# A change to a kernel

A Trainium2 kernel in raw Bass. Each change is traced through the code before it is run; then its result is given, and at the end why.

## The inputs

From the reference program:

~~~python
kernel_name = 'mk_seq_preln_d1_jaxref_r4_e22d92'
~~~

The reference program's inputs, by name, type and shape:

~~~text
L0_attn_x: float32 [4, 2048, 256]
L0_attn_mask: int32 [4, 512]
L0_attn_Wq: float32 [256, 256]
L0_attn_bq: float32 [256]
L0_attn_Wk: float32 [256, 256]
L0_attn_bk: float32 [256]
L0_attn_Wv: float32 [256, 256]
L0_attn_bv: float32 [256]
L0_attn_Wo: float32 [256, 256]
L0_attn_bo: float32 [256]
L0_ffn_router_w: float32 [8, 256]
L0_ffn_w1: float32 [8, 512, 256]
L0_ffn_b1: float32 [8, 512]
L0_ffn_w2: float32 [8, 256, 512]
L0_ffn_b2: float32 [8, 256]
~~~

## The kernel

This version passes the check below. Parts that the changes do not touch are left out, as marked.

~~~python
import math
from contextlib import ExitStack
import concourse.bass as bass
from concourse import mybir
F32, F16, BF16 = mybir.dt.float32, mybir.dt.float16, mybir.dt.bfloat16
I32, U32 = mybir.dt.int32, mybir.dt.uint32
ACT = mybir.ActivationFunctionType
ALU = mybir.AluOpType
AX = mybir.AxisListType
P = 128
B, S, D = 4, 2048, 256
H, HD = 16, 16
E, F = 8, 512
T = B * S
C = 128
STEPS = S // C
KC = D // P
VC = HD + 1
HC = H // KC
PAIRS = H // 2
STACK = 3 * 2 * HD
FC = F // P
MT = 256
CAP = T + MT
NT = (2 * T + E * (MT - 1)) // MT
DUMMY = E * CAP
ROWS = DUMMY + E * MT
ROW = D + 4
TOKEN, PROB1, PROB2, FIRST = range(D, ROW)
WS = 16.0
QS = 0.5
EPS = 1e-5
DEN_EPS = 1e-6 * QS * QS
C_IDENT, C_IOTA8, C_CAPS, C_TRI8, C_TILES = 0, 128, 136, 144, 208
C_POW, C_LN, C_PAD, C_TOKEN, C_END = 280, 284, 285, 287, 287 + STEPS * B
H_TRI, H_ONES, H_END = 0, 128, 256
B_IDENT, B_MASK, B_BLOCK, B_END = 0, P, P + C, P + C + KC * HC * VC
def constants():
# ... lines 39 to 56 left out
    b[:, B_BLOCK:] = np.tile(np.repeat(p[:, None] // HD == np.arange(HC), VC, axis=1), (1, KC))
    return f, h, b
def build(nc, x, wqkvo, bqk, bv, bo, rw, w1, b1, w2, b2, cf, ch, cb, out):
    qk_dram = nc.dram_tensor("qk_parts", (2, 2, 4, P, B * C), F16, kind="Internal").ap()
    xg_dram = nc.dram_tensor("expert_in", (ROWS, ROW), F32, kind="Internal").ap()
    x_steps = x.rearrange("(b i p) d -> i p b d", b=B, p=C)
    out_steps = out[0:T].rearrange("(b i p) d -> i p b d", b=B, p=C)
    with ExitStack() as ctx:
        def sem(name):
            return ctx.enter_context(nc.semaphore(name))
        def sb(name, shape, dt, where=ctx):
            return where.enter_context(nc.sbuf_tensor(name, shape, dt))
        def ps(name):
            return ctx.enter_context(nc.psum_tensor(name, [P, 512], F32))
# ... lines 71 to 74 left out
        cbs = sb("cbs", [P, B_END], BF16)
        b1s = sb("b1s", [P, E * FC], F32)
        table = sb("table", [1, 2, NT], I32)
        tile_expert = sb("tile_expert", [P, NT], F32)
        pads = sb("pads", [P, 2, ROW], F32)
        att = ExitStack()
        kst = sb("kst", [P, 2, PAIRS, B * C], F16, att)
        qst = sb("qst", [P, 2, PAIRS, 2, B * C], F16, att)
        ahl = sb("ahl", [P, 2, 2, H * C], F16, att)
        vhl = sb("vhl", [P, 2, 2, B, H * VC], F16, att)
        v = sb("v", [P, 2, B, H, VC], F32, att)
        qf = sb("qf", [P, 2, 2, B * C], F32, att)
        kf = sb("kf", [P, 2, B * C], F32, att)
        qkhl = sb("qkhl", [P, 2, 4, B * C], F16, att)
        bqks = sb("bqks", [P, 4], F32, att)
        negb = sb("negb", [P, 4], F32, att)
        linb = sb("linb", [P, 4], F32, att)
        bvs = sb("bvs", [P, D], F32, att)
        bos = sb("bos", [P, D], F32, att)
# ... lines 94 to 102 left out
        st2 = sb("st2", [P, B, 6], F32, att)
        mv2 = sb("mv2", [P, B, 2], F32, att)
        ve2 = sb("ve2", [P, B], F32, att)
        rs2 = sb("rs2", [P, B], F32, att)
        xn = sb("xn", [P, B, D], F32, att)
        xT = sb("xT", [P, 2, KC, B * C], F16, att)
        et = sb("et", [P, 2, B * C], F32, att)
        lt = sb("lt", [P, 2, B * C], F32, att)
        kn = sb("kn", [P, B, D], F32, att)
        state = sb("state", [P, B, KC, HC * VC], F32, att)
        ut = sb("ut", [P, KC * HC * VC], F32, att)
        rden = sb("rden", [P, 2, H], F32, att)
        at = sb("at", [P, D], F32, att)
        aT = sb("aT", [P, 2, KC, C], F16, att)
        x1 = sb("x1", [P, B, D], F32, att)
        xn2 = sb("xn2", [P, 2, B, ROW], F32, att)
        xn2T = sb("xn2T", [P, 2, KC, C], F32, att)
        lg = sb("lg", [P, B, E], F32, att)
        mx = sb("mx", [P, B, 8], F32, att)
        ix = sb("ix", [P, B, 8], U32, att)
        ixf = sb("ixf", [P, B, 2], F32, att)
        pd = sb("pd", [P, 2, B], F32, att)
# ... lines 125 to 153 left out
        row_token = sb("row_token", [P, NT, 2], I32, moe)
        to_token = sb("to_token", [P, 2, 2], I32, moe)
        moe.close()
        pF = [ps("pF0"), ps("pF1")]
        pS = [ps("pS0"), ps("pS1")]
        pO = ps("pO")
        pA = ps("pA")
        pU = ps("pU")
        pR = ps("pR")
        ident = cfs[:, C_IDENT:C_IDENT + P]
        block_mask = cbs[:, B_BLOCK:B_END]
        ident16 = cbs[:, B_IDENT:B_IDENT + P]
        mask16 = cbs[:, B_MASK:B_MASK + C].unsqueeze(1).to_broadcast([P, 4, C])
        route_bank = lambda c, b: [pR, pS[0], pS[1], pF[0]][b] if c == STEPS + 1 else pR
        LOGITS, POS = KC * C, KC * C + B * E
        consts_in = sem("consts_in")
        cf_in = sem("cf_in")
        CONSTS = 16 * 7
        passed = {nc.vector.engine: sem("passed_dve"), nc.gpsimd.engine: sem("passed_pool")}
# ... lines 173 to 184 left out
        ln2_st, ln2_mv, ln2_ve, ln2_rs = sem("ln2_st"), sem("ln2_mv"), sem("ln2_ve"), sem("ln2_rs")
        xn_done, xr_in, xr_done = sem("xn_done"), sem("xr_in"), sem("xr_done")
        xT_ps, xT_hi, xT_lo = sem("xT_ps"), sem("xT_hi"), sem("xT_lo")
        qk_ps, qk_neg, qk_lin, qk_f = sem("qk_ps"), sem("qk_neg"), sem("qk_lin"), sem("qk_f")
        qk_hi, qk_lo, qk_out = sem("qk_hi"), sem("qk_lo"), sem("qk_out")
        stack_in = [sem("stack_in0"), sem("stack_in1")]
        v_ps, v_done, v_hi, v_lo = sem("v_ps"), sem("v_done"), sem("v_hi"), sem("v_lo")
        kn_ps, kn_done = sem("kn_ps"), sem("kn_done")
        sc_ps, sc_hi, sc_lo = sem("sc_ps"), sem("sc_hi"), sem("sc_lo")
        o_ps, den_add, den_rec, at_done = sem("o_ps"), sem("den_add"), sem("den_rec"), sem("at_done")
        u_ps, ut_done, state_new = sem("u_ps"), sem("ut_done"), sem("state_new")
        aT_ps, aT_hi, aT_lo, wo_ps = sem("aT_ps"), sem("aT_hi"), sem("aT_lo"), sem("wo_ps")
        x1_done, x1_out = sem("x1_done"), sem("x1_out")
        xn2_done, xn2T_ps, xn2T_done, lg_ps = sem("xn2_done"), sem("xn2T_ps"), sem("xn2T_done"), sem("lg_ps")
        rt = sem("rt")
        top_gap, top_exp = sem("top_gap"), sem("top_exp")
        cnt_done, carry_done, pos_ps = sem("cnt_done"), sem("carry_done"), sem("pos_ps")
        slot_done = sem("slot_done")
        scat_out = [sem("scat_out0"), sem("scat_out1")]
        tot_ps, tail_done, tail_out, tab = sem("tot_ps"), sem("tail_done"), sem("tail_out"), sem("tab")
        TAB = 14
        RT = 11
        def front_of(j, c):
            return 2 * j + c, j + c // 2
        LOOP0, LOOP1 = 5, 15
        END = STEPS + 3
        def iterations(engine, body):
            body(0, 0)
            body(0, 1, back=False)
            body(0, 1, front=False)
            for c in range(2, LOOP0):
                body(0, c)
            with engine.Fori(0, (LOOP1 - LOOP0) // 2) as j:
                for c in (LOOP0, LOOP0 + 1):
                    body(j, c)
            for c in range(LOOP1, END):
                body(0, c)
        def real(j, c):
            return not isinstance(j, int) or 0 <= c < STEPS
# ... lines 224 to 235 left out
        def tiles(engine, body, first=-2):
            for c in range(first, 2):
                body(0, c)
            with engine.Fori(0, (NT - 5) // 2) as j:
                for c in (2, 3):
                    body(j, c)
            for c in range(2 + (NT - 5) // 2 * 2, NT):
                body(0, c)
        def is_tile(j, c):
            return not isinstance(j, int) or 0 <= c < NT
        def feature_rows(m, par):
            return qf[:, par, m] if m < 2 else kf[:, m - 2]
        def carry_wait(engine):
            engine.sem_inc(passed[engine.engine], 1)
# ... lines 250 to 320 left out
            def load(j, c):
                t, th = front_of(j, c)
                if not is_tile(j, c):
                    return
                row = sp.value_load(table[0:1, 0, bass.ds(t, 1)], min_val=0, max_val=ROWS - MT)
                if c >= 2:
                    sp.wait_ge(gt_ps, t - 1)
                    sp.wait_ge(meta, t - 1)
                sp.dma_start(xg[:, c % 2], xg_dram[bass.ds(row, MT), :].rearrange("(s p) d -> p s d", p=P)).then_inc(xg_in[c % 2], 16)
            tiles(sp, load, 0)
        @block.tensor
        def _(pe):
            def split3(out, lhs, rhs, n, first=True):
                terms = [(a, b_, k) for a, b_ in ((0, 0), (0, 1), (1, 0)) for k in range(n)]
                for t, (a, b_, k) in enumerate(terms):
                    mm = nc.tensor.matmul(out, lhs(a, k), rhs(b_, k), start=(t == 0), stop=(t == len(terms) - 1))
                return mm
            def body(j, c, front=True, back=True):
# ... lines 339 to 346 left out
                def x_transposes(k):
                    if k == 0:
                        pe.wait_ge(xn_done, 4 * i + 4)
                    if c >= 1:
                        pe.wait_ge(v_done, 2 * i - 1 + k)
                    for b in range(B):
                        mm = nc.tensor.transpose(pF[k][:, b * C:(b + 1) * C], xn[:, b, k * P:(k + 1) * P], ident)
                    mm.then_inc(xT_ps, 1)
                def project(m):
                    if m == 0:
                        pe.wait_ge(xT_lo, 2 * i + 2)
                    if m >= 2:
                        pe.wait_ge(qk_lin, 4 * i + m - 1)
                    w, k0 = m // 2, (m % 2) * P
                    if c == 0 and m % 2 == 0:
                        pe.wait_ge(wsplit_lo, w + 1)
                    split3(pF[m % 2][:], lambda a, k: was[:, a, w, k, k0:k0 + P], lambda a, k: xT[:, a, k], KC).then_inc(qk_ps, 1)
                def values(n):
                    pe.wait_ge(qk_lin, 4 * i + 3 + n)
                    if c == 0 and n == 0:
                        pe.wait_ge(wsplit_lo, 4)
                    for b in (2 * n, 2 * n + 1):
                        mm = split3(pF[n][:, (b % 2) * D:(b % 2 + 1) * D], lambda a, k: xT[:, a, k, b * C:(b + 1) * C],
                                    lambda a, k: was[:, a, 2, k], KC)
                    mm.then_inc(v_ps, 1)
                def k_rows(n):
                    if n == 0:
                        pe.wait_ge(qk_f, 4 * s + 4)
                        if not first_s:
                            pe.wait_ge(ut_done, 4 * s)
                    else:
                        pe.wait_ge(kn_done, 2 * s + 1)
                    for b in (2 * n, 2 * n + 1):
                        for k in range(KC):
                            c0 = (b % 2) * D + k * P
                            mm = nc.tensor.transpose(pU[:, c0:c0 + P], kf[:, k, b * C:(b + 1) * C], ident)
                    mm.then_inc(kn_ps, 1)
                def scores(b, n):
                    g = 16 * s + 4 * b + n
                    if b == n == 0:
                        pe.wait_ge(stack_in[sp_], 144 * (j + (c - 1) // 2 + 1))
                    if not (first_s and 4 * b + n < 2):
                        pe.wait_ge(sc_lo, g - 1)
                    o = pS[n % 2]
                    nc.tensor.matmul(o[:], ident16, mask16, start=True, stop=False, skip_group_check=True)
                    for e in range(2):
                        pr = 2 * n + e
                        mm = nc.tensor.matmul(o[:, e * 2 * C:(e + 1) * 2 * C], kst[0:STACK, sp_, pr, b * C:(b + 1) * C],
                                              qst[0:STACK, sp_, pr, :, b * C:(b + 1) * C], start=False, stop=(e == 1),
                                              skip_group_check=True)
                    mm.then_inc(sc_ps, 1)
                def attend(b):
                    g = 4 * s + b
                    if first_s:
                        pe.wait_ge(zero_set, 1)
                    else:
                        pe.wait_ge(state_new, 4 * s - 3 + b)
                    if not (first_s and b == 0):
                        pe.wait_ge(at_done, g)
                    for k in range(KC):
                        nc.tensor.matmul(pO[:, k * HC * VC:(k + 1) * HC * VC], qf[:, sp_, k, b * C:(b + 1) * C], state[:, b, k],
                                         start=(k == 0), stop=False, skip_group_check=True)
                    pe.wait_ge(sc_lo, 4 * g + 4)
                    pe.wait_ge(v_lo, s + 1)
                    for h in range(H):
                        for a, b_ in ((0, 0), (0, 1), (1, 0)):
                            mm = nc.tensor.matmul(pO[:, h * VC:(h + 1) * VC], ahl[:, b % 2, a, h * C:(h + 1) * C],
                                                  vhl[:, sp_, b_, b, h * VC:(h + 1) * VC], start=False,
                                                  stop=(h == H - 1 and a == 1), skip_group_check=True)
                    mm.then_inc(o_ps, 1)
                    pe.wait_ge(kn_done, 2 * s + 2)
                    if not (first_s and b == 0):
                        pe.wait_ge(ut_done, g)
                    for k in range(KC):
                        mm = nc.tensor.matmul(pU[:, k * HC * VC:(k + 1) * HC * VC], kn[:, b, k * P:(k + 1) * P],
                                              v[:, sp_, b, k * HC:(k + 1) * HC].rearrange("p h c -> p (h c)"), start=True, stop=True)
                    mm.then_inc(u_ps, 1)
                def out_transpose(s, b):
                    g = 4 * s + b
                    pe.wait_ge(at_done, g + 1)
                    for k in range(KC):
                        mm = nc.tensor.transpose(pA[:, k * C:(k + 1) * C], at[:, k * P:(k + 1) * P], ident)
                    mm.then_inc(aT_ps, 1)
                def out_project(s, b):
                    g = 4 * s + b
                    pe.wait_ge(aT_lo, g + 1)
                    if not (first_s and b == 0):
                        pe.wait_ge(x1_done, g)
                    split3(pA[:, D:2 * D], lambda a, k: aT[:, a, k], lambda a, k: was[:, a, 3, k], KC).then_inc(wo_ps, 1)
                def route_transpose(b):
                    g = 4 * r + b
                    pe.wait_ge(xn2_done, g + 1)
                    if b == 0 and not first_r:
                        pe.wait_ge(slot_done, r)
                    for k in range(KC):
                        mm = nc.tensor.transpose(route_bank(c, b)[:, k * C:(k + 1) * C], xn2[:, c % 2, b, k * P:(k + 1) * P], ident)
                    mm.then_inc(xn2T_ps, 1)
                def route_logits(b):
                    g = 4 * r + b
                    pe.wait_ge(xn2T_done, g + 1)
                    for k in range(KC):
                        mm = nc.tensor.matmul(pR[:, LOGITS + b * E:LOGITS + (b + 1) * E], xn2T[:, b % 2, k], rws[:, k],
                                              start=(k == 0), stop=(k == KC - 1))
                    mm.then_inc(lg_ps, 1)
                def route_positions():
                    pe.wait_ge(cnt_done, q + 1)
# ... lines 453 to 463 left out
                    nc.tensor.matmul(o, chs[:, H_ONES:H_ONES + P], carry[:].unsqueeze(1).to_broadcast([P, B, E]), start=False,
                                     stop=True, skip_group_check=True).then_inc(pos_ps, 1)
                if fr:
                    x_transposes(0)
# ... lines 468 to 505 left out
                    project(3)
                if bk:
                    out_transpose(s, 0)
                    scores(1, 2)
                if ro:
                    route_transpose(0)
                if bk:
                    scores(1, 3)
                    out_project(s, 0)
                    scores(2, 0)
                if ro:
                    route_logits(0)
                    route_transpose(1)
                if bk:
                    attend(1)
                    scores(2, 1)
                if ro:
                    route_logits(1)
                    route_transpose(2)
                if fr:
                    values(0)
                if bk:
                    out_transpose(s, 1)
                    scores(2, 2)
# ... lines 530 to 553 left out
            pe.wait_ge(slot_done, STEPS)
            nc.tensor.matmul(pR[:, 0:E], chs[:, H_ONES:H_ONES + P], carry[:], start=True, stop=True).then_inc(tot_ps, 1)
            def tile(j, c):
                t, th = front_of(j, c)
# ... lines 558 to 571 left out
                def turn():
                    pe.wait_ge(xg_in[c % 2], 16 * (j + (c + 2) // 2 + 1))
                    if c + 2 >= 2:
                        pe.wait_ge(gt_lo, t + 1)
                    for k in range(KC):
                        for s in range(MT // P):
                            mm = nc.tensor.transpose(rows_T[c % 2][:, k * MT + s * P:k * MT + (s + 1) * P],
                                                     xg[:, c % 2, s, k * P:(k + 1) * P], ident)
                    mm.then_inc(gt_ps, 1)
                def second_layer():
                    e = pe.value_load(table[0:1, 1, bass.ds(t, 1)], min_val=0, max_val=E - 1)
                    pe.wait_ge(g_lo, t + 1)
                    if c == 0:
                        pe.wait_ge(w2_lo, W2Q)
                    if c >= 2:
                        pe.wait_ge(y_done, t - 1)
                    for s in range(MT // P):
                        mm = split3(y_bank[c % 2][:, s * D:(s + 1) * D], lambda a, f: ghl[:, c % 2, a, f, s * P:(s + 1) * P],
                                    lambda a, f: w2s[:, a, bass.ds(e, 1), f].rearrange("p e d -> p (e d)"), FC)
                    mm.then_inc(y_ps, 1)
                if is_tile(j, c + 1):
                    hidden_layer()
# ... lines 594 to 600 left out
        def _(act):
            raw = kst[:].bitcast(F32).rearrange("p a b c -> p (a b c)")[:, 0:4 * KC * D]
            act.dma_start(cbs[:], cb).then_inc(consts_in, 16)
            act.dma_start(raw.rearrange("p (w n) -> p w n", w=4 * KC),
                          wqkvo.rearrange("w (k p) n -> p (w k) n", p=P)).then_inc(raw_in, 16)
            def normalise(i, half, first=False):
                if half == 0:
                    act.wait_ge(x_in, 16 * i + 16)
                    act.wait_ge(ln1_sh, i + 1)
                    if not first:
                        act.wait_ge(xT_ps, 2 * i)
                for b in (2 * half, 2 * half + 1):
                    nc.scalar.activation(xn[:, b], xs[:, b], ACT.Identity, bias=sh1[:, b:b + 1], scale=rs1[:, b:b + 1]).then_inc(xn_done, 1)
# ... lines 614 to 621 left out
            def body(j, c, front=True, back=True):
# ... lines 623 to 629 left out
                def kn_rows(n):
                    act.wait_ge(kn_ps, 2 * s + 1 + n)
                    if c >= 2:
                        act.wait_ge(u_ps, 4 * s)
                    nc.scalar.activation(kn[:, 2 * n:2 * n + 2].rearrange("p b d -> p (b d)"), pU[:], ACT.Copy).then_inc(kn_done, 1)
                def score_hi(b, n):
                    g = 16 * s + 4 * b + n
                    act.wait_ge(sc_ps, g + 1)
                    if n == 0 and not (c == 1 and b < 2):
                        act.wait_ge(o_ps, 4 * s + b - 1)
                    nc.scalar.activation(ahl[:, b % 2, 0, n * 4 * C:(n + 1) * 4 * C], pS[n % 2][:], ACT.Relu).then_inc(sc_hi, 1)
                def x_hi(k):
                    act.wait_ge(xT_ps, 2 * i + k + 1)
                    if c >= 1:
                        act.wait_ge(v_ps, 2 * i)
                    nc.scalar.activation(xT[:, 0, k], pF[k][:], ACT.Copy).then_inc(xT_hi, 1)
                def feature_in(m):
                    act.wait_ge(qk_ps, 4 * i + m + 1)
                    if not (c == 0 and m < 2):
                        act.wait_ge(qk_f, 4 * i + m - 1)
                    e_, l_ = et[:, m % 2], lt[:, m % 2]
                    nc.scalar.activation(e_, pF[m % 2][:], ACT.Relu, bias=negb[:, m:m + 1], scale=-1.0 / WS).then_inc(qk_neg, 1)
                    nc.scalar.activation(l_, pF[m % 2][:], ACT.Relu, bias=linb[:, m:m + 1], scale=QS / WS).then_inc(qk_lin, 1)
                def feature_exp(m):
                    e_ = et[:, m % 2]
                    act.wait_ge(qk_neg, 8 * i + 2 * m + 1)
                    nc.scalar.activation(e_, e_, ACT.Exp, bias=cfs[:, C_LN:C_LN + 1], scale=-1.0).then_inc(qk_neg, 1)
                def feature(m):
                    feature_in(m)
                    feature_exp(m)
                def qk_high(m):
                    act.wait_ge(qk_f, 4 * i + m + 1)
                    if c >= 1:
                        act.wait_ge(qk_out, 16 * i)
                    nc.scalar.activation(qkhl[:, 0, m], feature_rows(m, par), ACT.Copy).then_inc(qk_hi, 1)
                def v_high():
                    act.wait_ge(v_done, 2 * i + 2)
                    if c >= 2:
                        act.wait_ge(o_ps, 4 * (i - 1))
                    nc.scalar.activation(vhl[:, par, 0].rearrange("p b n -> p (b n)"),
                                         v[:, par].rearrange("p b h c -> p (b h c)"), ACT.Copy).then_inc(v_hi, 1)
                def row_copy(b):
                    g = 4 * r + b
                    act.wait_ge(xn2T_ps, g + 1)
                    if not (c == 2 and b < 2):
                        act.wait_ge(lg_ps, g - 1)
                    nc.scalar.activation(xn2T[:, b % 2].rearrange("p k n -> p (k n)"), route_bank(c, b)[:, 0:KC * C],
                                         ACT.Copy).then_inc(xn2T_done, 1)
                def out_hi(s, b):
                    g = 4 * s + b
                    act.wait_ge(aT_ps, g + 1)
                    nc.scalar.activation(aT[:, 0].rearrange("p k n -> p (k n)"), pA[:, 0:KC * C], ACT.Copy).then_inc(aT_hi, 1)
                def w1_high():
                    act.wait_ge(w1_in, 16 * i + 16)
                    nc.scalar.activation(w1s[:, 0, bass.ds(i, 1)].rearrange("p i f -> p (i f)"), w1raw[:], ACT.Copy,
                                         scale=WS).then_inc(w1_hi, 1)
# ... lines 686 to 713 left out
                    kn_rows(1)
                if fr:
                    qk_high(0)
                if bk:
                    score_hi(1, 0)
                if fr:
                    feature(2)
                    qk_high(1)
                if bk:
                    score_hi(1, 1)
                if bk:
                    out_hi(s, 0)
                    score_hi(1, 2)
                if ro:
                    row_copy(0)
                if bk:
                    score_hi(1, 3)
                if fr:
                    feature(3)
                    qk_high(2)
                if bk:
                    score_hi(2, 0)
                if ro:
                    row_copy(1)
                if fr:
                    qk_high(3)
                if bk:
                    score_hi(2, 1)
                if ro:
                    row_copy(2)
                if bk:
                    out_hi(s, 1)
                    score_hi(2, 2)
                if ro:
                    row_copy(3)
                if bk:
                    score_hi(2, 3)
                if bk:
                    score_hi(3, 0)
                    score_hi(3, 1)
                if nx:
                    normalise(i + 1, 0)
                if bk:
                    score_hi(3, 2)
                    out_hi(s, 2)
                    score_hi(3, 3)
                if nx:
                    normalise(i + 1, 1)
                if fr:
                    v_high()
                if fr and c < 2:
                    w1_high()
            def w2_high(n):
                act.wait_ge(w2_in[n], 16)
                nc.scalar.activation(w2s[:, 0, n * W2E:(n + 1) * W2E].rearrange("p e f d -> p (e f d)"),
                                     w2raw[:, n * W2E:(n + 1) * W2E].rearrange("p e f d -> p (e f d)"), ACT.Copy,
                                     scale=WS).then_inc(w2_hi, 1)
            iterations(act, body)
            for n in range(2, W2Q):
                w2_high(n)
            def tile(j, c):
                t, _ = front_of(j, c)
                if is_tile(j, c + 1):
# ... lines 777 to 780 left out
                    for f in range(FC):
                        act.wait_ge(h_ps, 2 * t + 3 + f // 2)
                        nc.scalar.activation(g[:, p1, f], hidden[p1][f // 2][:, (f % 2) * MT:(f % 2 + 1) * MT], ACT.Gelu,
                                             bias=b1s[:, bass.ds(e * FC + f, 1)], scale=1.0 / WS).then_inc(gelu, 1)
                if is_tile(j, c + 2):
                    act.wait_ge(gt_ps, t + 3)
                    if c + 2 >= 2:
                        act.wait_ge(h_ps, 2 * t + 2)
                    nc.scalar.activation(gT[:, c % 2, 0], rows_T[c % 2][:], ACT.Copy).then_inc(gt_hi, 1)
                if is_tile(j, c + 1):
                    act.wait_ge(gelu, 4 * t + 8)
                    if c + 1 >= 2:
                        act.wait_ge(y_ps, t)
                    nc.scalar.activation(ghl[:, p1, 0].rearrange("p f n -> p (f n)"), g[:, p1].rearrange("p f n -> p (f n)"),
                                         ACT.Copy).then_inc(g_hi, 1)
            act.wait_ge(tab, TAB)
            tiles(act, tile)
        @block.vector
        def _(dve):
            V = nc.vector
            V.memset(state[:].rearrange("p a b c -> p (a b c)"), 0.0).then_inc(zero_set, 1)
            V.memset(carry[:], 0.0).then_inc(zero_set, 1)
            for par in range(2):
                V.memset(v[:, par].rearrange("p b h c -> p (b h) c")[:, :, HD:VC], 1.0).then_inc(ones_set, 1)
            def norm_moments(i, st, mv, ve, sems):
                dve.wait_ge(sems[0], 4 * i + 4)
                carry_wait(dve)
                for b in range(B):
                    V.bn_aggr(mv[:, b], st[:, b]).then_inc(sems[1], 1)
                dve.wait_ge(sems[1], 4 * i + 4)
                V.tensor_scalar(ve[:], mv[:, :, 1], EPS, None, ALU.add).then_inc(sems[2], 1)
            def stats2(s, b):
                dve.wait_ge(x1_done, 4 * s + b + 1)
                V.bn_stats(st2[:, b], x1[:, b]).then_inc(ln2_st, 1)
            def norm1_stats(i):
                dve.wait_ge(x_in, 16 * i + 16)
                for b in range(B):
                    V.bn_stats(st1[:, b], xs[:, b]).then_inc(ln1_st, 1)
            def norm1_shift(i, first=False):
                dve.wait_ge(ln1_rs, i + 1)
                if not first:
                    dve.wait_ge(xn_done, 4 * i)
                V.scalar_tensor_tensor(sh1[:], mv1[:, :, 0], -1.0, rs1[:], ALU.mult, ALU.mult).then_inc(ln1_sh, 1)
            def body(j, c, front=True, back=True):
# ... lines 825 to 830 left out
                par, sp_, rp, qp = c % 2, (c - 1) % 2, c % 2, (c - 3) % 2
                def score_lo(b, n):
                    dve.wait_ge(sc_hi, 16 * s + 4 * b + n + 1)
                    cols = slice(n * 4 * C, (n + 1) * 4 * C)
                    V.scalar_tensor_tensor(ahl[:, b % 2, 1, cols], pS[n % 2][:], 0.0, ahl[:, b % 2, 0, cols], ALU.max,
                                           ALU.subtract).then_inc(sc_lo, 1)
                def x_lo(k):
                    dve.wait_ge(xT_hi, 2 * i + k + 1)
                    V.tensor_tensor(xT[:, 1, k], pF[k][:], xT[:, 0, k], ALU.subtract).then_inc(xT_lo, 1)
                def norm2_apply(half):
                    if half == 0:
                        dve.wait_ge(ln2_rs, r + 1)
                        if c >= 4:
                            dve.wait_ge(scat_out[rp], 128 * rh)
                    for b in (2 * half, 2 * half + 1):
                        V.tensor_scalar(xn2[:, rp, b, 0:D], x1[:, b], mv2[:, b, 0:1], rs2[:, b:b + 1], ALU.subtract,
                                        ALU.mult).then_inc(xn2_done, 1)
                def attention(b):
                    g = 4 * s + b
                    dve.wait_ge(o_ps, g + 1)
                    o = pO[:, 0:H * VC].rearrange("p (h c) -> p h c", c=VC)
                    V.tensor_scalar(rden[:, 0], o[:, :, HD], DEN_EPS, None, ALU.add).then_inc(den_add, 1)
                    dve.wait_ge(den_add, g + 1)
                    V.reciprocal(rden[:, 1], rden[:, 0]).then_inc(den_rec, 1)
                    dve.wait_ge(den_rec, g + 1)
                    if not (c == 1 and b == 0):
                        dve.wait_ge(aT_ps, g)
                    V.tensor_tensor(at[:].rearrange("p (h c) -> p h c", c=HD), o[:, :, 0:HD],
                                    rden[:, 1].unsqueeze(2).to_broadcast([P, H, HD]), ALU.mult).then_inc(at_done, 1)
                def state_part(b):
                    g = 4 * s + b
                    dve.wait_ge(u_ps, g + 1)
                    if not (c == 1 and b == 0):
                        dve.wait_ge(state_new, g)
                    V.tensor_tensor(ut[:], pU[:, 0:KC * HC * VC], block_mask, ALU.mult).then_inc(ut_done, 1)
                def out_lo(s, b):
                    g = 4 * s + b
                    dve.wait_ge(aT_hi, g + 1)
                    V.tensor_tensor(aT[:, 1].rearrange("p k n -> p (k n)"), pA[:, 0:KC * C], aT[:, 0].rearrange("p k n -> p (k n)"),
                                    ALU.subtract).then_inc(aT_lo, 1)
                def residual(s, b, buffer):
                    g = 4 * s + b
                    dve.wait_ge(wo_ps, g + 1)
                    if b == 0:
                        dve.wait_ge(xr_done, s + 1)
                        if c >= 2:
                            dve.wait_ge(x1_out, 16 * s)
                            dve.wait_ge(xn2_done, 4 * s)
                    V.scalar_tensor_tensor(x1[:, b], pA[:, D:2 * D], 1.0 / WS, xr[:, buffer, b], ALU.mult, ALU.add).then_inc(x1_done, 1)
                    stats2(s, b)
                def values(n):
                    dve.wait_ge(v_ps, 2 * i + 1 + n)
                    if c >= 2 and n == 0:
                        dve.wait_ge(u_ps, 4 * (i - 1))
                    V.scalar_tensor_tensor(v[:, par, 2 * n:2 * n + 2, :, 0:HD],
                                           pF[n][:].rearrange("p (b h c) -> p b h c", b=2, h=H), 1.0 / WS,
                                           bvs[:].rearrange("p (h c) -> p h c", h=H).unsqueeze(1).to_broadcast([P, 2, H, HD]),
                                           ALU.mult, ALU.add).then_inc(v_done, 1)
                links = [0]
                def link(step, ins):
                    links[0] = links[0] % RT + 1
                    ins.then_inc(rt, 1)
                    dve.wait_ge(rt, RT * step + links[0])
                def router():
# ... lines 895 to 902 left out
                    for b in range(B):
                        ins = V.max_index(ix[:, b], mx[:, b], lg[:, b])
                    V.tensor_tensor(pd[:, 0], mx[:, :, 1], mx[:, :, 0], ALU.subtract).then_inc(top_gap, 1)
                    link(r, ins)
                    link(r, V.tensor_copy(ixf[:], ix[:, :, 0:2]))
                    link(r, V.tensor_tensor(oh[:].rearrange("p b t e -> p (b t) e"),
                                            cfs[:, C_IOTA8:C_IOTA8 + E].unsqueeze(1).to_broadcast([P, 2 * B, E]),
                                            ixf[:].rearrange("p b t -> p (b t)").unsqueeze(2).to_broadcast([P, 2 * B, E]), ALU.is_equal))
                    V.tensor_tensor(cnt[:], oh[:, :, 0], oh[:, :, 1], ALU.add).then_inc(cnt_done, 1)
                def row_data():
                    links[0] = 5
                    V.tensor_copy(token_col[:, qp, :, TOKEN], cfs[:, bass.ds(q * B + C_TOKEN, B)])
                    V.tensor_copy(xn2[:, qp, :, FIRST], ixf[:, :, 0])
                    dve.wait_ge(top_exp, q + 1)
                    link(q, V.tensor_scalar(pd[:, 0], pd[:, 1], 1.0, None, ALU.add))
                    link(q, V.reciprocal(pd[:, 0], pd[:, 0]))
                    V.tensor_copy(xn2[:, qp, :, PROB1], pd[:, 0])
                    V.tensor_tensor(xn2[:, qp, :, PROB2], pd[:, 0], pd[:, 1], ALU.mult)
                def router_slots():
                    dve.wait_ge(pos_ps, q + 1)
                    caps = cfs[:, C_CAPS:C_CAPS + E].unsqueeze(1).to_broadcast([P, B, E])
                    link(q, V.tensor_tensor(pos[:], pR[:, POS:POS + B * E].rearrange("p (b e) -> p b e", b=B), caps, ALU.add))
                    link(q, V.tensor_tensor(sel[:], oh[:], pos[:].unsqueeze(2).to_broadcast([P, B, 2, E]), ALU.mult))
                    link(q, V.tensor_reduce(slf[:], sel[:].rearrange("p b t e -> p (b t) e"), AX.X, ALU.add))
                    if c >= 5:
                        dve.wait_ge(scat_out[qp], 128 * qh)
                    V.tensor_copy(cur[:, qp], slf[:]).then_inc(slot_done, 1)
                    with nc.allow_low_precision("counts up to 128 are exact in float16"):
                        link(q, V.tensor_reduce(ctmp[:], cnt[:].rearrange("p b e -> p e b"), AX.X, ALU.add))
                        V.tensor_tensor(carry[:], carry[:], ctmp[:], ALU.add).then_inc(carry_done, 1)
                    assert links[0] == RT, links
                def w1_low():
                    dve.wait_ge(w1_hi, i + 1)
                    V.scalar_tensor_tensor(w1s[:, 1, bass.ds(i, 1)].rearrange("p i f -> p (i f)"), w1raw[:], WS,
                                           w1s[:, 0, bass.ds(i, 1)].rearrange("p i f -> p (i f)"), ALU.mult, ALU.subtract).then_inc(w1_lo, 1)
                if fr:
                    x_lo(0)
# ... lines 940 to 945 left out
                if ro:
                    out_lo(r, 3)
                if ro:
                    residual(r, 2, c % 2)
                if bk:
                    score_lo(0, 1)
                if sc:
                    row_data()
                    router_slots()
                if fr and c >= 2:
                    w1_low()
                if bk:
                    score_lo(0, 2)
                if ro:
                    residual(r, 3, c % 2)
                    norm_moments(r, st2, mv2, ve2, (ln2_st, ln2_mv, ln2_ve))
                if bk:
                    score_lo(0, 3)
                    score_lo(1, 0)
                if bk:
                    attention(0)
                    state_part(0)
                if ro:
                    norm2_apply(0)
                if bk:
                    score_lo(1, 1)
                    out_lo(s, 0)
                    score_lo(1, 2)
                if ro:
# ... lines 975 to 978 left out
                if bk:
                    score_lo(1, 3)
                    residual(s, 0, sp_)
                    score_lo(2, 0)
                if nx:
                    norm1_stats(i + 1)
                if bk:
                    attention(1)
                    state_part(1)
                if nx:
                    norm_moments(i + 1, st1, mv1, ve1, (ln1_st, ln1_mv, ln1_ve))
                if bk:
                    score_lo(2, 1)
                if fr:
                    values(0)
                if bk:
                    out_lo(s, 1)
                    score_lo(2, 2)
                    score_lo(2, 3)
                    residual(s, 1, sp_)
                if nx:
                    norm1_shift(i + 1)
                if bk:
                    score_lo(3, 0)
                    score_lo(3, 1)
                    attention(2)
                    state_part(2)
                    score_lo(3, 2)
                    out_lo(s, 2)
# ... lines 1008 to 1024 left out
            dve.wait_ge(consts_in, CONSTS)
            V.tensor_scalar(negb[:], bqks[:], -1.0, None, ALU.mult).then_inc(bias_prep, 1)
            V.tensor_scalar(linb[:], bqks[:], QS, None, ALU.mult).then_inc(bias_prep, 1)
            raw = kst[:].bitcast(F32).rearrange("p a b c -> p (a b c)")[:, 0:4 * KC * D].rearrange("p (w k n) -> p w k n", w=4, k=KC)
            def attention_weight(w):
                dve.wait_ge(wsplit_hi, w + 1)
                V.scalar_tensor_tensor(was[:, 1, w], raw[:, w], WS, was[:, 0, w], ALU.mult, ALU.subtract).then_inc(wsplit_lo, 1)
            attention_weight(0)
            V.memset(pads[:].rearrange("p s d -> p (s d)"), 0.0)
            def w2_low(n):
                dve.wait_ge(w2_hi, n + 1)
                lot = lambda x: x.rearrange("p e f d -> p (e f d)")
                V.scalar_tensor_tensor(lot(w2s[:, 1, n * W2E:(n + 1) * W2E]), lot(w2raw[:, n * W2E:(n + 1) * W2E]), WS,
                                       lot(w2s[:, 0, n * W2E:(n + 1) * W2E]), ALU.mult, ALU.subtract).then_inc(w2_lo, 1)
            iterations(dve, body)
            done = [0]
            def chain(ins):
                done[0] += 1
                ins.then_inc(tab, 1)
                dve.wait_ge(tab, done[0])
            dve.wait_ge(tot_ps, 1)
            caps = cfs[:, C_CAPS:C_CAPS + E]
            chain(V.tensor_copy(tiles_f[:, 0], pR[:, 0:E]))
            V.tensor_tensor(tails_i[:], tiles_f[0:1, 0], caps[0:1], ALU.add).then_inc(tail_done, 1)
            chain(V.tensor_scalar(tiles_i[:], tiles_f[:, 0], float(MT - 1), None, ALU.add))
            chain(V.tensor_scalar(tiles_i[:], tiles_i[:], int(math.log2(MT)), None, ALU.logical_shift_right))
# ... lines 1051 to 1069 left out
            def tile(j, c):
# ... lines 1071 to 1092 left out
                if is_tile(j, c):
# ... lines 1094 to 1099 left out
                    V.scalar_tensor_tensor(yt[:, c % 2], y_bank[c % 2][:].rearrange("p (s d) -> p s d", s=2), 1.0 / WS,
                                           b2s[:, bass.ds(e, 1)].to_broadcast([P, 2, D]), ALU.mult, ALU.add).then_inc(y_biased, 1)
                    dve.wait_ge(y_biased, t + 1)
                    for s in range(MT // P):
                        weight = row_prob[:, bass.ds(t, 1), s:s + 1].rearrange("p t s -> p (t s)")
                        V.tensor_scalar(yt[:, c % 2, s], yt[:, c % 2, s], weight, None, ALU.mult).then_inc(y_done, 1)
            tiles(dve, tile)
        @block.gpsimd
        def _(pool):
            G = nc.gpsimd
            pool.wait_ge(cf_in, 16)
            def rstd(i, ve, rs, made, done):
                pool.wait_ge(made, i + 1)
                G.tensor_tensor(rs[:], ve[:], cfs[:, C_POW:C_POW + B], ALU.pow).then_inc(done, 1)
            def add_bo(i, c):
                pool.wait_ge(xr_in, 16 * i + 16)
                G.tensor_tensor(xr[:, c % 2], xr[:, c % 2], bos[:].unsqueeze(1).to_broadcast([P, B, D]), ALU.add).then_inc(xr_done, 1)
            def body(j, c, front=True, back=True):
                i, _ = front_of(j, c)
# ... lines 1119 to 1124 left out
                def feature(m):
                    pool.wait_ge(qk_neg, 8 * i + 2 * m + 2)
                    pool.wait_ge(qk_lin, 4 * i + m + 1)
                    if c >= 2 and m == 0:
                        pool.wait_ge(o_ps, 4 * (i - 1))
                    if c >= 1 and m == 2:
                        pool.wait_ge(kn_ps, 2 * i)
                    G.tensor_tensor(feature_rows(m, par), et[:, m % 2], lt[:, m % 2], ALU.add).then_inc(qk_f, 1)
                def low(m):
                    pool.wait_ge(qk_hi, 4 * i + m + 1)
                    G.tensor_tensor(qkhl[:, 1, m], feature_rows(m, par), qkhl[:, 0, m], ALU.subtract).then_inc(qk_lo, 1)
                def state_add(b):
                    g = 4 * s + b
                    pool.wait_ge(ut_done, g + 1)
                    pool.wait_ge(o_ps, g + 1)
                    sb_ = state[:, b].rearrange("p k n -> p (k n)")
                    G.tensor_tensor(sb_, sb_, ut[:], ALU.add).then_inc(state_new, 1)
                def scatter(b):
                    if b == 0:
                        pool.wait_ge(slot_done, q + 1)
                        carry_wait(pool)
                    for t in range(2):
                        G.indirect_dma_start(xg_dram, bass.IndirectOffsetOnAxis(ap=cur[:, qp, 2 * b + t:2 * b + t + 1], axis=0),
                                             xn2[:, qp, b], None).then_inc(scat_out[qp], 16)
                def v_low():
                    pool.wait_ge(v_hi, i + 1)
                    G.tensor_tensor(vhl[:, par, 1].rearrange("p b n -> p (b n)"), v[:, par].rearrange("p b h c -> p (b h c)"),
                                    vhl[:, par, 0].rearrange("p b n -> p (b n)"), ALU.subtract).then_inc(v_lo, 1)
                if nx and c < 2:
                    rstd(i + 1, ve1, rs1, ln1_ve, ln1_rs)
                if fr:
                    feature(0)
                if ro:
                    rstd(r, ve2, rs2, ln2_ve, ln2_rs)
                if fr:
                    feature(1)
                    low(0)
# ... lines 1162 to 1214 left out
def kernel(**inputs):
# ... lines 1216 to 1237 left out
    for name, val in data.items():
        arrays[name] = np.ascontiguousarray(val)
        args.append(nc.dram_tensor(name, arrays[name].shape, mybir.dt.from_np(arrays[name].dtype), kind="ExternalInput").ap())
    args.append(nc.dram_tensor("out", (T + MT, D), F32, kind="ExternalOutput").ap())
# ... lines 1242 to 1245 left out
~~~

## The check

Each version is built for the chip and then run in the instruction-level simulator with its race detector on. The run must end, and the outputs must be finite and agree with the reference within bounds. A version can fail by a data race, a semaphore race, a deadlock, NaN or inf, wrong values, a read of memory that it has not written, or a refusal by the build. The simulator fills memory that was never written with NaN and refuses most reads of bytes that still belong to an earlier tile.

## Change 1, to the kernel above

~~~diff
--- before.py
+++ after.py
@@ -16,6 +16,8 @@
 STEPS = S // C
 KC = D // P
 VC = HD + 1
+VW = VC + HD
+WIDE = H - 1
 HC = H // KC
 PAIRS = H // 2
 STACK = 3 * 2 * HD
@@ -81,7 +83,7 @@
         kst = sb("kst", [P, 2, PAIRS, B * C], F16, att)
         qst = sb("qst", [P, 2, PAIRS, 2, B * C], F16, att)
         ahl = sb("ahl", [P, 2, 2, H * C], F16, att)
-        vhl = sb("vhl", [P, 2, 2, B, H * VC], F16, att)
+        vhl = sb("vhl", [P, 2, B, H, VW], F16, att)
         v = sb("v", [P, 2, B, H, VC], F32, att)
         qf = sb("qf", [P, 2, 2, B * C], F32, att)
         kf = sb("kf", [P, 2, B * C], F32, att)
@@ -112,6 +114,7 @@
         state = sb("state", [P, B, KC, HC * VC], F32, att)
         ut = sb("ut", [P, KC * HC * VC], F32, att)
         rden = sb("rden", [P, 2, H], F32, att)
+        low_sums = sb("low_sums", [P, WIDE, HD], F32, att)
         at = sb("at", [P, D], F32, att)
         aT = sb("aT", [P, 2, KC, C], F16, att)
         x1 = sb("x1", [P, B, D], F32, att)
@@ -160,6 +163,8 @@
         pA = ps("pA")
         pU = ps("pU")
         pR = ps("pR")
+        heads = bass.AP(pO, 0, [list(pO[:].ap[0]), [VW, H], [1, VC]])
+        heads_low = pO[:, 0:WIDE * VW].rearrange("p (h c) -> p h c", c=VW)[:, :, VC:VW]
         ident = cfs[:, C_IDENT:C_IDENT + P]
         block_mask = cbs[:, B_BLOCK:B_END]
         ident16 = cbs[:, B_IDENT:B_IDENT + P]
@@ -191,7 +196,7 @@
         v_ps, v_done, v_hi, v_lo = sem("v_ps"), sem("v_done"), sem("v_hi"), sem("v_lo")
         kn_ps, kn_done = sem("kn_ps"), sem("kn_done")
         sc_ps, sc_hi, sc_lo = sem("sc_ps"), sem("sc_hi"), sem("sc_lo")
-        o_ps, den_add, den_rec, at_done = sem("o_ps"), sem("den_add"), sem("den_rec"), sem("at_done")
+        o_ps, o_low, o_sum, den_add, den_rec, at_done = sem("o_ps"), sem("o_low"), sem("o_sum"), sem("den_add"), sem("den_rec"), sem("at_done")
         u_ps, ut_done, state_new = sem("u_ps"), sem("ut_done"), sem("state_new")
         aT_ps, aT_hi, aT_lo, wo_ps = sem("aT_ps"), sem("aT_hi"), sem("aT_lo"), sem("wo_ps")
         x1_done, x1_out = sem("x1_done"), sem("x1_out")
@@ -404,15 +409,21 @@
                     if not (first_s and b == 0):
                         pe.wait_ge(at_done, g)
                     for k in range(KC):
-                        nc.tensor.matmul(pO[:, k * HC * VC:(k + 1) * HC * VC], qf[:, sp_, k, b * C:(b + 1) * C], state[:, b, k],
+                        nc.tensor.matmul(heads[:, k * HC:(k + 1) * HC], qf[:, sp_, k, b * C:(b + 1) * C],
+                                         state[:, b, k].rearrange("p (h c) -> p h c", c=VC),
                                          start=(k == 0), stop=False, skip_group_check=True)
                     pe.wait_ge(sc_lo, 4 * g + 4)
                     pe.wait_ge(v_lo, s + 1)
                     for h in range(H):
-                        for a, b_ in ((0, 0), (0, 1), (1, 0)):
-                            mm = nc.tensor.matmul(pO[:, h * VC:(h + 1) * VC], ahl[:, b % 2, a, h * C:(h + 1) * C],
-                                                  vhl[:, sp_, b_, b, h * VC:(h + 1) * VC], start=False,
-                                                  stop=(h == H - 1 and a == 1), skip_group_check=True)
+                        high, low = (ahl[:, b % 2, a, h * C:(h + 1) * C] for a in range(2))
+                        width = VW if h < WIDE else VC
+                        nc.tensor.matmul(pO[:, h * VW:h * VW + width], high, vhl[:, sp_, b, h, 0:width], start=False,
+                                         stop=False, skip_group_check=True)
+                        if h >= WIDE:
+                            nc.tensor.matmul(pO[:, h * VW:h * VW + HD], high, vhl[:, sp_, b, h, VC:VW], start=False,
+                                             stop=False, skip_group_check=True)
+                        mm = nc.tensor.matmul(pO[:, h * VW:h * VW + VC], low, vhl[:, sp_, b, h, 0:VC], start=False,
+                                              stop=(h == H - 1), skip_group_check=True)
                     mm.then_inc(o_ps, 1)
                     pe.wait_ge(kn_done, 2 * s + 2)
                     if not (first_s and b == 0):
@@ -512,11 +523,11 @@
                 if bk:
                     scores(1, 3)
                     out_project(s, 0)
-                    scores(2, 0)
                 if ro:
                     route_logits(0)
                     route_transpose(1)
                 if bk:
+                    scores(2, 0)
                     attend(1)
                     scores(2, 1)
                 if ro:
@@ -638,6 +649,12 @@
                     if n == 0 and not (c == 1 and b < 2):
                         act.wait_ge(o_ps, 4 * s + b - 1)
                     nc.scalar.activation(ahl[:, b % 2, 0, n * 4 * C:(n + 1) * 4 * C], pS[n % 2][:], ACT.Relu).then_inc(sc_hi, 1)
+                def low_copy(b):
+                    g = 4 * s + b
+                    act.wait_ge(o_ps, g + 1)
+                    if not (c == 1 and b == 0):
+                        act.wait_ge(o_sum, g)
+                    nc.scalar.activation(low_sums[:], heads_low, ACT.Copy).then_inc(o_low, 1)
                 def x_hi(k):
                     act.wait_ge(xT_ps, 2 * i + k + 1)
                     if c >= 1:
@@ -666,8 +683,8 @@
                     act.wait_ge(v_done, 2 * i + 2)
                     if c >= 2:
                         act.wait_ge(o_ps, 4 * (i - 1))
-                    nc.scalar.activation(vhl[:, par, 0].rearrange("p b n -> p (b n)"),
-                                         v[:, par].rearrange("p b h c -> p (b h c)"), ACT.Copy).then_inc(v_hi, 1)
+                    nc.scalar.activation(vhl[:, par, :, :, 0:VC].rearrange("p b h c -> p (b h) c"),
+                                         v[:, par].rearrange("p b h c -> p (b h) c"), ACT.Copy).then_inc(v_hi, 1)
                 def row_copy(b):
                     g = 4 * r + b
                     act.wait_ge(xn2T_ps, g + 1)
@@ -720,8 +737,8 @@
                     feature(2)
                     qk_high(1)
                 if bk:
+                    low_copy(0)
                     score_hi(1, 1)
-                if bk:
                     out_hi(s, 0)
                     score_hi(1, 2)
                 if ro:
@@ -738,6 +755,7 @@
                 if fr:
                     qk_high(3)
                 if bk:
+                    low_copy(1)
                     score_hi(2, 1)
                 if ro:
                     row_copy(2)
@@ -751,6 +769,7 @@
                 if bk:
                     score_hi(3, 0)
                     score_hi(3, 1)
+                    low_copy(2)
                 if nx:
                     normalise(i + 1, 0)
                 if bk:
@@ -763,6 +782,8 @@
                     v_high()
                 if fr and c < 2:
                     w1_high()
+                if bk:
+                    low_copy(3)
             def w2_high(n):
                 act.wait_ge(w2_in[n], 16)
                 nc.scalar.activation(w2s[:, 0, n * W2E:(n + 1) * W2E].rearrange("p e f d -> p (e f d)"),
@@ -847,15 +868,16 @@
                                         ALU.mult).then_inc(xn2_done, 1)
                 def attention(b):
                     g = 4 * s + b
-                    dve.wait_ge(o_ps, g + 1)
-                    o = pO[:, 0:H * VC].rearrange("p (h c) -> p h c", c=VC)
-                    V.tensor_scalar(rden[:, 0], o[:, :, HD], DEN_EPS, None, ALU.add).then_inc(den_add, 1)
+                    dve.wait_ge(o_low, g + 1)
+                    V.tensor_scalar(rden[:, 0], heads[:, :, HD], DEN_EPS, None, ALU.add).then_inc(den_add, 1)
                     dve.wait_ge(den_add, g + 1)
                     V.reciprocal(rden[:, 1], rden[:, 0]).then_inc(den_rec, 1)
+                    V.tensor_tensor(heads[:, 0:WIDE, 0:HD], heads[:, 0:WIDE, 0:HD], low_sums[:], ALU.add).then_inc(o_sum, 1)
                     dve.wait_ge(den_rec, g + 1)
+                    dve.wait_ge(o_sum, g + 1)
                     if not (c == 1 and b == 0):
                         dve.wait_ge(aT_ps, g)
-                    V.tensor_tensor(at[:].rearrange("p (h c) -> p h c", c=HD), o[:, :, 0:HD],
+                    V.tensor_tensor(at[:].rearrange("p (h c) -> p h c", c=HD), heads[:, :, 0:HD],
                                     rden[:, 1].unsqueeze(2).to_broadcast([P, H, HD]), ALU.mult).then_inc(at_done, 1)
                 def state_part(b):
                     g = 4 * s + b
@@ -952,16 +974,16 @@
                 if sc:
                     row_data()
                     router_slots()
+                if bk:
+                    score_lo(0, 2)
+                if ro:
+                    residual(r, 3, c % 2)
+                    norm_moments(r, st2, mv2, ve2, (ln2_st, ln2_mv, ln2_ve))
+                if bk:
+                    score_lo(0, 3)
+                    score_lo(1, 0)
                 if fr and c >= 2:
                     w1_low()
-                if bk:
-                    score_lo(0, 2)
-                if ro:
-                    residual(r, 3, c % 2)
-                    norm_moments(r, st2, mv2, ve2, (ln2_st, ln2_mv, ln2_ve))
-                if bk:
-                    score_lo(0, 3)
-                    score_lo(1, 0)
                 if bk:
                     attention(0)
                     state_part(0)
@@ -985,16 +1007,16 @@
                 if bk:
                     attention(1)
                     state_part(1)
+                    score_lo(2, 1)
                 if nx:
                     norm_moments(i + 1, st1, mv1, ve1, (ln1_st, ln1_mv, ln1_ve))
-                if bk:
-                    score_lo(2, 1)
-                if fr:
-                    values(0)
                 if bk:
                     out_lo(s, 1)
                     score_lo(2, 2)
                     score_lo(2, 3)
+                if fr:
+                    values(0)
+                if bk:
                     residual(s, 1, sp_)
                 if nx:
                     norm1_shift(i + 1)
@@ -1148,8 +1170,9 @@
                                              xn2[:, qp, b], None).then_inc(scat_out[qp], 16)
                 def v_low():
                     pool.wait_ge(v_hi, i + 1)
-                    G.tensor_tensor(vhl[:, par, 1].rearrange("p b n -> p (b n)"), v[:, par].rearrange("p b h c -> p (b h c)"),
-                                    vhl[:, par, 0].rearrange("p b n -> p (b n)"), ALU.subtract).then_inc(v_lo, 1)
+                    parts = vhl[:, par].rearrange("p b h c -> p (b h) c")
+                    G.tensor_tensor(parts[:, :, VC:VW], v[:, par].rearrange("p b h c -> p (b h) c")[:, :, 0:HD],
+                                    parts[:, :, 0:HD], ALU.subtract).then_inc(v_lo, 1)
                 if nx and c < 2:
                     rstd(i + 1, ve1, rs1, ln1_ve, ln1_rs)
                 if fr:
~~~

### Trace

1. Hunks in order.
 - Constants: `VW = VC + HD` = 33 and `WIDE = H - 1` = 15.
 - `vhl` becomes `[P, 2, B, H, VW]`: per head, 17 high columns then 16 low ones.
 - `low_sums` is added, fp32 `[P, 15, 16]`. `heads` and `heads_low` are views of bank `pO`. Semaphores `o_low` and `o_sum` are added.
 - PE `attend`: output stride 33, and one wide matmul replaces two narrow ones. `scores(2, 0)` moves behind `route_transpose(1)`.
 - ACT: `low_copy(0..3)` added; `v_high` writes a strided view.
 - DVE: `attention` waits on `o_low` and adds in place in `pO`. `w1_low`, `score_lo(2, 1)` and `values(0)` move.
 - Pool: `v_low` writes columns VC:VW.

2. Does `pO` hold the wider layout? Heads 0 to 14 use 15*33 = 495 columns; head 15 takes 495 to 511. That is exactly 512 fp32, one bank. `heads` has step 33, count 16, inner 17: its last element is 15*33+16 = 511. `heads_low` cuts 0:495 into 15 by 33 and takes 17:33. Both stay in bounds.

3. Do the accumulation bits give the right sums? The k=0 state matmul has `start=(k == 0)`, which clears the bits of the whole bank on the written quadrants. The two state matmuls then write columns 33h to 33h+16 for all 16 heads. For h=0 the wide matmul writes 0 to 32: columns 0 to 16 add, while 17 to 32 have clear bits and overwrite. The Trainium skill's PSUM page describes that choice as made element by element along columns, so one matmul may do both. The `low` matmul adds into 0 to 16. For h=15 the width is 17; the extra matmul adds high times low into 495 to 510, where bits are set. No second `start` comes within the group. DVE's in-place write leaves the bits alone, and the next group's `start` clears them.

4. Is a product lost? Old terms: hi·vhi, hi·vlo, lo·vhi. New: hi·vhi and lo·vhi in the first 17 columns; hi·vlo in the low columns, added for heads 0 to 14 by `V.tensor_tensor(heads[:, 0:WIDE, 0:HD], ..., low_sums[:], ALU.add)`, and already present for head 15. The low part of the ones column, dropped now, was 1 - 1 = 0. The denominator at column HD is complete, and the in-place add does not touch it.

5. Who writes `vhl` before it is read? `v_high` writes `vhl[:, par, :, :, 0:VC]`; b and h merge because 16*33 = 528 is the b step. `v_low` writes VC:VW after `pool.wait_ge(v_hi, i + 1)`. PE waits `v_lo` s+1, which covers both. Reuse: at i=2 the wait `o_ps` 4 covers step 0's four reads of parity 0. Odd strides start at multiples of 2 bytes, legal for fp16.

6. Can accesses to `pO` or `low_sums` race? For g=0: `o_ps` reaches 1, ACT copies, `o_low` reaches 1, DVE reads the denominators and adds in place (`o_sum` 1), then waits `o_sum` 1 before reading the sums for `at`. PE's next group waits `at_done` 1. So PE, ACT and DVE take the bank in turn. For g=1 ACT waits `o_sum` 1 before rewriting `low_sums`; for g=63 it waits 63. In the loop, g follows s, so the count holds there too. The exempted case is only c=1, b=0. Each increment is on its producing instruction.

7. Are the operands legal? The in-place add has one PSUM input and one SBUF input, with fp32 output to PSUM. The ACT copy goes from PSUM to fp32 SBUF. Pool touches only SBUF. State matmuls move 8 by 17 = 136 columns into 8 by 17. Nothing is refused on these lines. Space: `vhl` goes from 8704 to 8448 bytes and `low_sums` adds 960, so growth is 704 bytes; the total cannot be formed.

8. Does `low_copy(0)` block a needed ACT instruction? It needs `attend(0)`, hence `sc_lo` 4s·4+4 and scores through (0,3), all earlier on ACT. `kn_rows(1)`, `feature(2)` and `qk_high(1)` are also earlier. `qk_high(1)` needs Pool `feature(1)`, behind `rstd(r)`, which needs DVE `norm_moments(r)`; that stands before `attention(0)`. No cycle appears. The PE lines placing `attend(0)` are left out, but it must precede `out_transpose(s, 0)`, where prior waits reach only earlier ACT work.

9. Correction of one count in step 8: the wait is `sc_lo` 4g+4 with g=4s, thus 16s+4. The argument is unchanged.

10. Does moving `scores(2, 0)` close a loop? `route_logits(0)` needs `row_copy(0)`, before `score_hi(1, 3)` on ACT. `route_transpose(1)` needs `norm2_apply(0)`, before `score_lo(1, 1)`. ACT's `score_hi(2, 0)` simply comes later. `scores(2, 0)` needs `sc_lo` 16s+7, namely (1,2). Then `attend(1)` needs (1,3) and `at_done` from `attention(0)`: all reachable.

11. `low_copy(1)` stands after `qk_high(3)`, which needs Pool `feature(3)`. A Pool order putting `state_add(1)` or `rstd(i + 1)` before `feature(3)` would close a cycle through `attention(1)`. Those Pool lines are left out, so this stays open. `low_copy(2)` needs `attend(2)`; `score_hi(3, 1)` before it needs only `score_lo(2, 3)`, which no longer sits behind `values(0)`.

12. `low_copy(3)` follows `v_high`, which needs `v_done` 2i+2 from DVE `values(1)`. If DVE ran `attention(3)` before `values(1)`, a wait cycle would follow. That tail is left out; no printed line shows that order. `w1_high` at c=1 needs a load behind earlier-step work.

13. Do the DVE moves matter? `w1_low` after `score_lo(1, 0)` needs `w1_hi`; for c≥2 its ACT source is in left-out lines. `values(0)` after `score_lo(2, 3)`: PE `values(0)` precedes `scores(2, 2)`, and scores through (3,1) wait only on `sc_lo`. The moved `score_lo(2, 1)` reads bank `pS[1]` with its own `sc_hi` wait.

14. Weighing: layout, sums, bits and handshakes close. The riskiest new access is ACT's read of `pO` beside DVE, closed by `dve.wait_ge(o_low, g + 1)`. The remaining risk is a wait cycle through left-out Pool and DVE order (steps 11 and 12). The forecast is that the version passes.

Verdict before the run: it passes the check (chance of passing: 79 in 100).

### Result

The version passed the check.

## Why change 1 passed

A near version failed with a data race:

~~~text
PsumBankConflict: PSUM bank conflict (core 0): Activation READ(pO) and the earlier DVE READ(pO) both use PSUM bank 4, partitions 0-31, and nothing orders them: the earlier instruction is DVE instruction #59 and engine Activation is only synchronized with DVE instructions through #57.
Prior Instruction I-7214 : DVE TensorScalarPtr wait:S[o_ps]>=1 out=[dt.float32@rden_set:[[32, 128], [1, 16]]] in=[dt.float32@pO_set+16:[[512, 128], [33, 16]], 0.00000025] op0=AluOpType.add reverse0=False op1=AluOpType.bypass reverse1=False apply_transpose=False is_tensor_scalar_addr=False is_scalar_tensor_tensor=False is_tensor_tensor_scan=False negate_second_output=False  update:S[den_add]++1
[cut]
~~~

From that version to this one:

~~~diff
--- before.py
+++ after.py
@@ -869,9 +869,8 @@
                 def attention(b):
                     g = 4 * s + b
-                    dve.wait_ge(o_ps, g + 1)
+                    dve.wait_ge(o_low, g + 1)
                     V.tensor_scalar(rden[:, 0], heads[:, :, HD], DEN_EPS, None, ALU.add).then_inc(den_add, 1)
                     dve.wait_ge(den_add, g + 1)
                     V.reciprocal(rden[:, 1], rden[:, 0]).then_inc(den_rec, 1)
-                    dve.wait_ge(o_low, g + 1)
                     V.tensor_tensor(heads[:, 0:WIDE, 0:HD], heads[:, 0:WIDE, 0:HD], low_sums[:], ALU.add).then_inc(o_sum, 1)
                     dve.wait_ge(den_rec, g + 1)
~~~

The easiest place to break is bank `pO`, which gains a second reader on another engine. `low_copy` reads `heads_low` on ACT after `o_ps` g+1, while `attention` reads `heads[:, :, HD]` on DVE. Disjoint columns give no protection. The Trainium skill's PSUM page states the deciding rule: two engines may not access one bank × quadrant at once, reads against reads included.

`dve.wait_ge(o_low, g + 1)` at the head of `attention` keeps it right. ACT's copy must finish before DVE's first read, and `o_low` implies `o_ps`. On the other side, PE's next group waits for `at_done`, so the next copy follows DVE's last read.

The near version kept `o_ps` there and waited for `o_low` only before the in-place add. Its message shows this: I-7214 carries `wait:S[o_ps]>=1`, reads `pO_set+16` with step 33, 16 times (the denominators), and conflicts with an Activation READ(pO) on bank 4. That READ is likely `low_copy(0)`, since the Activation instruction is cut from the message. On a chip the page predicts `PSUM_COLLISION` and wrong read data if the reads overlap (not run).

Layout holds too: 15·33 + 17 = 512 columns, one bank.

The trace in hindsight. Step 6 decided it, and step 14 named the wait that the near version placed too late.

Two steps contain false words. Step 9's "Correction of one count" corrects nothing: 4s·4+4 already equals 16s+4. Step 11's `score_hi(3, 1)` "needs only `score_lo(2, 3)`" is too narrow. Its own wait is `sc_ps` 16s+14. The `sc_lo` 16s+12 wait belongs to PE's `scores(3, 1)`, whose queue also holds `values(0)` with its `qk_lin` wait.

Steps 8, 11, 12 and 13 lean on left-out order. Step 11's "Those Pool lines are left out" overlooks one printed line: for `c < 2`, under `if nx and c < 2:`, `rstd(i + 1, ...)` stands before `feature(0)`. Step 12's load "behind earlier-step work" is a guess. The pass settles their deadlock doubts for the built program in the simulator, without showing the hidden lines, and proves nothing about the chip.

To carry over. When a change gives a PSUM bank a reader on a second engine, check that every access by the first engine, its earliest read included, is ordered against it. Read-read pairs and disjoint columns in the same bank and quadrant still conflict.
